# A change to a kernel

A Trainium2 kernel in raw Bass. Each change is traced through the code before it is run; then its result is given, and at the end why.

## The inputs

The reference program's inputs, by name, type and shape:

~~~text
x: float32 [8, 256, 512]
ctx_2048: float32 [8, 256, 512]
mask_BxS2_bk0: bool [8, 256]
L0_xattn_q_w: float32 [512, 512]
L0_xattn_q_b: float32 [512]
L0_xattn_k_w: float32 [512, 512]
L0_xattn_k_b: float32 [512]
L0_xattn_v_w: float32 [512, 512]
L0_xattn_v_b: float32 [512]
L0_xattn_k_img_w: float32 [512, 512]
L0_xattn_k_img_b: float32 [512]
L0_xattn_v_img_w: float32 [512, 512]
L0_xattn_v_img_b: float32 [512]
L0_xattn_o_w: float32 [512, 512]
L0_xattn_o_b: float32 [512]
L0_xattn_norm_q_w: float32 [512]
L0_xattn_norm_k_w: float32 [512]
L0_xattn_norm_k_img_w: float32 [512]
L0_ffn_gate_weight: float32 [64, 512]
L0_ffn_w_gate: float32 [64, 512, 192]
L0_ffn_w_up: float32 [64, 512, 192]
L0_ffn_w_down: float32 [64, 192, 512]
L1_ffn_gate_w: float32 [1408, 512]
L1_ffn_up_w: float32 [1408, 512]
L1_ffn_down_w: float32 [512, 1408]
L1_ffn_gate_s: float32 [1408]
L1_ffn_up_s: float32 [1408]
L1_ffn_down_s: float32 [512]
~~~

## The kernel

This version passes the check below. Parts that the changes do not touch are left out, as marked.

~~~python
from contextlib import ExitStack
import numpy as np
import concourse.bass as bass
from concourse import mybir
F32 = mybir.dt.float32
F32R = mybir.dt.float32r
F16 = mybir.dt.float16
I32 = mybir.dt.int32
U32 = mybir.dt.uint32
U8 = mybir.dt.uint8
ALU = mybir.AluOpType
ACT = mybir.ActivationFunctionType
AX = mybir.AxisListType
P = 128
B, S, D = 8, 256, 512
T = B * S
NT = T // P
TPB = S // P
DC = D // P
NH, HD = 16, 32
HG = P // HD
E, K, I = 64, 8, 192
NBLK = T * K // P + E
GB = 4
NTAB = NBLK + 2 * GB
IB = I - P
NWB = 3
WORDS, WORDS_AT = 3, (1, 9, 17, 25)
F, FC = 1408, 1408 // P
LN_EPS, RMS_EPS = 1e-5, 1e-6
LOW_BITS = 0xFFF
SLOT_TOP = 65536.0
class Steps:
    def __init__(self, nc, ctx, name, names, lag=4):
        self.sem, self.names, self.lag, self.at = ctx.enter_context(nc.semaphore(name)), names, lag, 0
    def start(self, eng):
        eng.sem_inc(self.sem, self.lag * len(self.names))
    def done(self, ins, name):
        assert self.names[self.at] == name, (self.names[self.at], name)
        self.at = (self.at + 1) % len(self.names)
        ins.then_inc(self.sem, 1)
    def value(self, unit, name):
        return (unit + self.lag) * len(self.names) + self.names.index(name) + 1
    def wait(self, eng, unit, name):
        eng.wait_ge(self.sem, self.value(unit, name))
def apart(eng, sem):
    eng.sem_inc(sem, 1)
class Chain:
    def __init__(self, nc, ctx, name, eng=None):
        self.sem, self.n, self.eng = ctx.enter_context(nc.semaphore(name)), 0, eng
    def __call__(self, ins):
# ... lines 52 to 206 stand in the diff
    slots = range(SLOTS + 5)
    with ExitStack() as ctx:
        sb = lambda name, shape, dt=F32: ctx.enter_context(nc.sbuf_tensor(name, shape, dt))
        ps = lambda name, shape, dt=F32: ctx.enter_context(nc.psum_tensor(name, shape, dt))
        low, tot, inv = [sb(n, [P, BUFS, PAIR, TPB]) for n in ("low", "tot", "inv")]
        prob = sb("prob", [P, BUFS, PAIR, TPB, S])
        probT = sb("probT", [P, 2, HG, TPB, S])
        pS = [ps(f"pS{i}", [P, PAIR, TPB, S]) for i in range(2)]
        pT = [ps(f"pT{j}", [P, TPB, S]) for j in range(PAIR)]
# ... lines 216 to 218 left out
        dveM, dveR = Steps(nc, ctx, "a_dveM", ["M"]), Steps(nc, ctx, "a_dveR", ["R"])
        dveT, actT = Steps(nc, ctx, "a_dveT", ["T0", "T1", "T2"]), Steps(nc, ctx, "a_actT", ["T3"])
        actE, actO = Steps(nc, ctx, "a_actE", ["E"]), Steps(nc, ctx, "a_actO", ["O"])
        poolN = Steps(nc, ctx, "a_poolN", ["N0", "N1"])
        zero, s_zero, s_rest = sb("zero", [P, D]), ctx.enter_context(nc.semaphore("a_zero")), ctx.enter_context(nc.semaphore("a_rest"))
        s_words = ctx.enter_context(nc.semaphore("a_words"))
        HIGHS, LOWS = range(8, 8 + DC), range(12, 12 + DC)
        s_wo, s_high = ctx.enter_context(nc.semaphore("a_wo")), ctx.enter_context(nc.semaphore("a_wo_high"))
        block = ctx.enter_context(nc.Block())
# ... lines 228 to 233 stand in the diff
                eng.dma_start(rest[n], zero[:, :]).then_inc(s_rest, 16)
            half = DC * F
            eng.dma_start(ffn_gu[:, 0:half], a["ffn_gT"].rearrange("p c f -> p (c f)")).then_inc(s_words, 16)
            eng.dma_start(ffn_gu[:, half:2 * half], a["ffn_uT"].rearrange("p c f -> p (c f)")).then_inc(s_words, 16)
            eng.dma_start(ffn_d, a["ffn_dT"].rearrange("p f d -> p (f d)")).then_inc(s_words, 16)
            eng.wait_ge(s_rest, 16 * (NBLK - T * K // P))
            eng.wait_ge(s_words, 48)
        def place_of(s):
            u, x = divmod(s, PAIRS)
            return u, x, u // DC, u % DC
        def turned(eng, u, j):
            if j < HG - 1:
                dveT.wait(eng, u, f"T{j}")
            else:
                actT.wait(eng, u, "T3")
        @block.tensor
        def _(eng):
            for x in (peS, peT, peO):
                x.start(eng)
            def scores(s):
                u, x, b, g = place_of(s)
                actE.wait(eng, s - 2, "E")
                for h in range(TPB):
                    for i in range(PAIR):
                        rows = bass.ts(x * PAIR + i, HD)
# ... lines 259 to 270 left out
            def products(u):
                b, g = u // DC, u % DC
                actO.wait(eng, u - 2, "O")
                for j in GH:
                    turned(eng, u, j)
                for kt in range(TPB):
                    for j in GH:
                        m = eng.matmul(pO[u % 2][bass.ts(j, HD), :], V[:, b * TPB + kt, g * P + j * HD:g * P + (j + 1) * HD],
                                       probT[:, u % 2, j, kt, :], start=kt == 0, stop=kt == TPB - 1)
                peO.done(m, "O")
# ... lines 281 to 288 left out
        def _(eng):
            for x in (dveM, dveR, dveT):
                x.start(eng)
            for s in slots:
# ... lines 293 to 302 left out
                if 0 <= c < SLOTS:
                    u, x, b, g = place_of(c)
                    for i in range(PAIR):
                        j = x * PAIR + i
                        if j < HG - 1:
                            peT.wait(eng, c, f"T{i}")
# ... lines 309 to 311 left out
        def _(eng):
            for x in (actE, actT, actO):
                x.start(eng)
            for s in slots:
                c = s - 3
                if 0 <= c < SLOTS and c % PAIRS == PAIRS - 1:
                    u, x, b, g = place_of(c)
                    peT.wait(eng, c, f"T{PAIR - 1}")
                    peO.wait(eng, u - 2, "O")
                    actT.done(eng.activation(probT[:, u % 2, HG - 1, :, :], pT[PAIR - 1][:, :, :], ACT.Copy), "T3")
                if s < SLOTS:
                    dveM.wait(eng, s, "M")
                    peT.wait(eng, s - BUFS, f"T{PAIR - 1}")
                    dveR.wait(eng, s - BUFS, "R")
                    for i in range(PAIR):
                        for h in range(TPB):
                            e = eng.activation(prob[:, s % BUFS, i, h, :], pS[s % 2][:, i, h, :], ACT.Exp, bias=low[:, s % BUFS, i, h:h + 1],
                                               scale=-1.0, accum_out=tot[:, s % BUFS, i, h:h + 1])
                    actE.done(e, "E")
                if s in HIGHS:
                    eng.wait_ge(s_wo, 16)
                    eng.activation(Wo[0][:, s - HIGHS[0], :], Wraw[:, s - HIGHS[0], :], ACT.Copy).then_inc(s_high, 1)
# ... lines 334 to 338 left out
        def _(eng):
            poolN.start(eng)
            eng.memset(zero[:, :], 0.0).then_inc(s_zero, 1)
            for s in range(SLOTS):
                dveR.wait(eng, s, "R")
                for i in range(PAIR):
                    w = prob[:, s % BUFS, i, :, :]
                    poolN.done(eng.tensor_tensor(w, w, inv[:, s % BUFS, i, :].unsqueeze(2).to_broadcast([P, TPB, S]), ALU.mult), f"N{i}")
                if s in LOWS:
                    c = s - LOWS[0]
                    eng.wait_ge(s_high, c + 1)
                    eng.tensor_tensor(Wo[1][:, c, :], Wraw[:, c, :], Wo[0][:, c, :].bitcast(F32), ALU.subtract)
# ... lines 351 to 357 left out
def route(nc, a, h_dram, X, qT, Wo, L, mask16, cum16, m8, ident):
    tiles, HBUF = range(NT), 4
    THREE = ((0, 0), (0, 1), (1, 0))
    with ExitStack() as ctx:
        sb = lambda name, shape, dt=F32: ctx.enter_context(nc.sbuf_tensor(name, shape, dt))
        ps = lambda name, shape, dt=F32: ctx.enter_context(nc.psum_tensor(name, shape, dt))
        sem = lambda name: ctx.enter_context(nc.semaphore(name))
        Wr = sb("router_w", [P, DC, E])
        oT = [sb(f"oT_{h}", [P, 2, DC, P], F32R) for h in ("high", "low")]
        h, hT = sb("h", [P, HBUF, D]), sb("hT", [P, 2, DC, P])
        stats, mv, lnp = sb("ln2_stats", [P, 2, 6]), sb("ln2_mv", [P, 2, 2]), sb("ln2_scale_shift", [P, 2, 2])
        minus_half, rest = sb("r_minus_half", [P, 1]), sb("rest", [P, E])
        po, ph, pl = [ps(f"po{i}", [P, D]) for i in range(2)], [ps(f"ph{i}", [P, D]) for i in range(2)], [ps(f"pl{i}", [P, E]) for i in range(2)]
        s_r, s_h, s_half, s_apart = sem("r_r"), [sem(f"r_h{i}") for i in range(HBUF)], sem("r_half"), sem("r_apart")
        peO, peH, peL = Steps(nc, ctx, "r_peO", ["o"]), Steps(nc, ctx, "r_peH", ["hT"]), Steps(nc, ctx, "r_peL", ["l"])
        dveO, dveX = Steps(nc, ctx, "r_dveO", ["oTl"]), Steps(nc, ctx, "r_dveX", ["x", "stats", "mv"])
        dveS = Steps(nc, ctx, "r_dveS", ["shift"])
# ... lines 375 to 377 left out
        block = ctx.enter_context(nc.Block())
        @block.sync
        def _(eng):
            eng.dma_start(Wr[:, :, :], a["router_wT"]).then_inc(s_r, 16)
            for t in tiles:
                actH.wait(eng, t, "h")
                eng.dma_start(h_dram[bass.ts(t, P), :], h[:, t % HBUF, :]).then_inc(s_h[t % HBUF], 16)
            for s in s_h:
                eng.wait_ge(s, 16 * NT // HBUF)
        @block.gpsimd
        def _(eng):
            pool.start(eng)
            eng.memset(minus_half[:, :], -0.5).then_inc(s_half, 1)
            eng.wait_ge(s_half, 1)
            for t in tiles:
                dveX.wait(eng, t, "mv")
                actH.wait(eng, t - 2, "h")
                pool.done(eng.tensor_scalar_add(lnp[:, t % 2, 0:1], mv[:, t % 2, 1:2], LN_EPS), "var")
                pool.wait(eng, t, "var")
                pool.done(eng.tensor_tensor(lnp[:, t % 2, 0:1], lnp[:, t % 2, 0:1], minus_half[:, :], ALU.pow), "rstd")
# ... lines 398 to 443 left out
            def turned(t):
                peH.wait(eng, t, "hT")
                peL.wait(eng, t - 2, "l")
                actT.done(eng.activation(hT[:, t % 2, :, :], ph[t % 2][:, :].rearrange("p (c n) -> p c n", c=DC), ACT.Copy), "hT")
# ... lines 448 to 463 left out
            def residual(t):
                peO.wait(eng, t, "o")
                dveX.done(eng.tensor_tensor(X[:, t, :], po[t % 2][:, :], X[:, t, :], ALU.add), "x")
                dveX.wait(eng, t, "x")
                apart(eng, s_apart)
                dveX.done(eng.bn_stats(stats[:, t % 2, :], X[:, t, :]), "stats")
                dveX.wait(eng, t, "stats")
                pool.wait(eng, t - 2, "var")
                dveS.wait(eng, t - 2, "shift")
                dveX.done(eng.bn_aggr(mv[:, t % 2, :], stats[:, t % 2, :]), "mv")
            def shift(t):
                pool.wait(eng, t, "rstd")
                dveS.done(eng.scalar_tensor_tensor(lnp[:, t % 2, 1:2], mv[:, t % 2, 0:1], -1.0, lnp[:, t % 2, 0:1], ALU.mult, ALU.mult), "shift")
# ... lines 477 to 515 left out
        sb = lambda name, shape, dt=F32: ctx.enter_context(nc.sbuf_tensor(name, shape, dt))
        ps = lambda name, shape, dt=F32: ctx.enter_context(nc.psum_tensor(name, shape, dt))
        sem = lambda name: ctx.enter_context(nc.semaphore(name))
        before, ones16 = sb("before", [P, P], F16), sb("ones16", [P, P], F16)
        nblk, one_e, end, first16 = sb("nblk", [P, E]), sb("one_e", [P, E]), sb("end", [P, E]), sb("first16", [P, E], F16)
        key, key8 = sb("key", [P, NT, E]), sb("key8", [P, NT, K])
        slot_f, blk_f, row_f, step = [sb(n, [P, NT, K]) for n in ("slot_f", "blk_f", "row_f", "step")]
# ... lines 523 to 537 left out
        s_tab, s_tab2, s_apart = sem("l_tab"), sem("l_tab2"), sem("l_apart")
        dveH, actH, peL = Steps(nc, ctx, "l_dveH", ["hot"]), Steps(nc, ctx, "l_actH", ["hot"]), Steps(nc, ctx, "l_peL", ["list"])
        block = ctx.enter_context(nc.Block())
# ... lines 541 to 566 left out
        def _(eng):
            peL.start(eng)
            eng.wait_ge(s_signs, 1)
            eng.matmul(pcnt[:, :], ones16[:, :], cum16[:, NT - 1, :], start=True, stop=True).then_inc(s_count, 1)
            for i in range(2):
                eng.matmul(prank[i][:, :], before[:, :], mask16[:, 8 * i:8 * i + 8, :], start=True, stop=False)
            eng.matmul(prank[0][:, E:8 * E], ones16[:, :], cum16[:, 0:7, :], start=False, stop=False)
            eng.matmul(prank[1][:, :], ones16[:, :], cum16[:, 7:15, :], start=False, stop=False)
            eng.wait_ge(s_first, 1)
            for i in range(2):
                eng.matmul(prank[i][:, :], ones16[:, :], first16[:, :].unsqueeze(1).to_broadcast([P, 8, E]),
                           start=False, stop=True).then_inc(s_slot, 1)
            for t in range(NT):
                dveH.wait(eng, t, "hot")
                actH.wait(eng, t, "hot")
                for k in range(K):
                    m = eng.matmul(plist[:, :], hotr[:, t % 2, k, :], hotb[:, t % 2, k, :], start=t == 0 and k == 0, stop=t == NT - 1 and k == K - 1)
                peL.done(m, "list")
# ... lines 585 to 605 left out
        def _(eng):
            for n in range(NWB):
                W.load(eng, n, n, W.s_landing[n])
            eng.dma_start(Wgu[:, :, :, :].rearrange("p n c f -> p (n c f)").bitcast(F32), ffn_gu).then_inc(s_ffn, 16)
            for n in range(NWB):
                W.landed(eng, W.s_landing[n], 1)
            for n in range(NWB, NWB + 2):
                W.raw_free(eng, n - NWB, s_apart)
                W.load(eng, n, n - NWB, W.s_landing[NWB])
                if n == NWB:
                    W.landed(eng, W.s_landing[NWB], 1)
            eng.wait_ge(s_tab, 1)
            eng.dma_start(tab_dram[0:P, :], tab[:, 0, :]).then_inc(s_tab2, 16)
            eng.dma_start(tab_dram[P:NTAB, :], tab[0:NTAB - P, 1, :]).then_inc(s_tab2, 16)
            eng.wait_ge(s_tab2, 32)
            eng.dma_start(blk_tab[0:1, :], tab_dram.rearrange("(o b) v -> o (b v)", o=1)).then_inc(s_tab2, 16)
            eng.wait_ge(s_tab2, 48)
# ... lines 623 to 691 left out
        sb = lambda name, shape, dt=F32: ctx.enter_context(nc.sbuf_tensor(name, shape, dt))
        sem = lambda name: ctx.enter_context(nc.semaphore(name))
        self.a = a
        self.raw_gu, self.raw_d = sb("raw_gu", [P, NWB * DC, 2 * I]), sb("raw_d", [P, NWB * 2, D])
        self.gu = [sb(f"wgu_{h}", [P, NWB * DC, 2 * I], F32R) for h in ("high", "low")]
        self.d = [sb(f"wd_{h}", [P, NWB * 2, D], F32R) for h in ("high", "low")]
# ... lines 698 to 708 left out
        at = bass.ds(buf * DC, DC)
# ... lines 710 to 712 left out
        at = bass.ds(buf * 2, 2)
# ... lines 714 to 716 left out
        at = bass.ds(buf * DC, DC)
# ... lines 718 to 720 left out
        at = bass.ds(buf * 2, 2)
        eng.tensor_tensor(self.d[1][:, at, :], self.raw_d[:, at, :], self.d[0][:, at, :].bitcast(F32), ALU.subtract).then_inc(self.s_low_d, 1)
    def raw_free(self, eng, n, s_apart):
        for low in (self.s_low_gu, self.s_low_d):
# ... lines 725 to 739 left out
        sb = lambda name, shape, dt=F32: ctx.enter_context(nc.sbuf_tensor(name, shape, dt))
        ps = lambda name, shape, dt=F32: ctx.enter_context(nc.psum_tensor(name, shape, dt))
        sem = lambda name: ctx.enter_context(nc.semaphore(name))
# ... lines 743 to 745 left out
        xg, xT = sb("xg", [P, GB, D], F32R), [sb(f"bxT{h}", [P, 2, DC, P], F32R) for h in "hl"]
        act_g, hid, hidTm, y = sb("act_g", [P, 2, I]), sb("hid", [P, 2, I]), sb("hidTm", [P, 2, 2, P], F32R), sb("y", [P, 2, D])
        px, pg, ph, py = [[ps(f"m_{n}{i}", [P, D]) for i in range(2)] for n in ("x", "g", "h", "y")]
        s_g, s_apart = [sem(f"m_g{u}") for u in range(GB)], sem("m_apart")
# ... lines 750 to 755 left out
        dveX, dveH, dveT = Steps(nc, ctx, "m_dveX", ["xTl"]), Steps(nc, ctx, "m_dveH", ["h"]), Steps(nc, ctx, "m_dveT", ["hTc", "hTl"])
        actX, actS = Steps(nc, ctx, "m_actX", ["xTh"]), Steps(nc, ctx, "m_actS", ["silu"])
# ... lines 758 to 760 left out
        block = ctx.enter_context(nc.Block())
# ... lines 762 to 765 left out
        def begun(eng, b, most=E - NWB):
# ... lines 767 to 903 left out
            def turned(b, u):
                actX.wait(eng, b, "xTh")
                peG.wait(eng, b - 2, "g")
                dveX.done(eng.tensor_tensor(xT[1][:, u % 2, :, :], px[u % 2][:, :].rearrange("p (c n) -> p c n", c=DC),
                                            xT[0][:, u % 2, :, :].bitcast(F32), ALU.subtract), "xTl")
# ... lines 909 to 963 left out
            def turned(b, u):
                peX.wait(eng, b, "xT")
                peG.wait(eng, b - 2, "g")
                actX.done(eng.activation(xT[0][:, u % 2, :, :], px[u % 2][:, :].rearrange("p (c n) -> p c n", c=DC), ACT.Copy), "xTh")
# ... lines 968 to 1006 left out
def finish(nc, a, out, y_dram, X, spares, spare, slot8, w8, Wgu, Wdn, ffn_d, low_bits, s_ffn, ident):
# ... lines 1008 to 1012 left out
    with ExitStack() as ctx:
        sb = lambda name, shape, dt=F32: ctx.enter_context(nc.sbuf_tensor(name, shape, dt))
        ps = lambda name, shape, dt=F32: ctx.enter_context(nc.psum_tensor(name, shape, dt))
        sem = lambda name: ctx.enter_context(nc.semaphore(name))
# ... lines 1017 to 1019 left out
        stats, mv, lnp = sb("n_stats", [P, TPB, 6]), sb("n_mv", [P, TPB, 2]), sb("n_lnp", [P, TPB, 2])
        stats4, mv4, lnp4 = sb("n_stats4", [P, TPB, 6]), sb("n_mv4", [P, TPB, 2]), sb("n_lnp4", [P, TPB, 2])
        xn = spare[0].rearrange("p (i d) -> p i d", i=TPB)
        x3T = spare[1].rearrange("p (i c n) -> p i c n", i=TPB, c=DC)
        x4T = [sb(f"x4T_{h}", [P, DC, S], F32R) for h in ("high", "low")]
        score, nmax, tot, inv = sb("score", [P, TPB, S]), sb("nmax", [P, TPB, 2]), sb("mtot", [P, TPB]), sb("minv", [P, TPB])
# ... lines 1026 to 1028 left out
        hT = [sb(f"hT_{h}", [P, FC, S], F32R) for h in ("high", "low")]
        ones, minus_half = sb("f_ones", [P, 1]), sb("minus_half", [P, TPB])
        odd_f, odd, exact = sb("odd_f", [P, D]), sb("odd", [P, 1]), sb("exact", [1, 1], I32)
        px, pgu, py = [[ps(f"f_{n}{i}", [P, D]) for i in range(2)] for n in ("x", "g", "y")]
        psc, ppT = ps("f_sc", [P, TPB, S]), ps("f_pT", [P, TPB, S])
        s_g, s_m, s_s, s_apart = [[sem(f"f_g{i}_{k}") for k in range(K)] for i in TI], sem("f_m"), sem("f_s"), sem("f_apart")
# ... lines 1035 to 1038 left out
        poolR, poolR4 = Steps(nc, ctx, "f_poolR", ["eps", "rstd"]), Steps(nc, ctx, "f_poolR4", ["eps4", "rstd4"])
# ... lines 1040 to 1042 left out
        dveC = Steps(nc, ctx, "f_dveC", ["neg"] + each("sc", "max", "nmax", "inv", "invv", "x", "st4", "mv4") + ["shift4"] + each("x4Tl"))
        dveH = Steps(nc, ctx, "f_dveH", [f"h{f}" for f in fs])
        dveY = Steps(nc, ctx, "f_dveY", [n for i in TI for n in (f"s{i}", f"o{i}")])
        actC = Steps(nc, ctx, "f_actC", each("n", "x3T", "e", "pT") + each("n4_", "x4Th"))
        actG, actH = Steps(nc, ctx, "f_actG", [f"g{f}" for f in fs]), Steps(nc, ctx, "f_actH", [f"h{f}" for f in fs])
        block = ctx.enter_context(nc.Block())
# ... lines 1049 to 1098 left out
                step.done(eng.tensor_scalar_add(ln[:, :, 0], m[:, :, 1], LN_EPS), "eps" + tag)
                step.wait(eng, b, "eps" + tag)
                step.done(eng.tensor_tensor(ln[:, :, 0], ln[:, :, 0], minus_half[:, :], ALU.pow), "rstd" + tag)
# ... lines 1102 to 1217 left out
        def _(eng):
# ... lines 1219 to 1230 left out
            def moments(b, step, tag, last, written, st, m):
                for i in TI:
                    written.wait(eng, b, last.format(i))
                    apart(eng, s_apart)
                    step.done(eng.bn_stats(st[:, i, :], X[:, b * TPB + i, :]), f"st{tag}{i}")
                for i in TI:
                    step.wait(eng, b, f"st{tag}{i}")
                    apart(eng, s_apart)
                    step.done(eng.bn_aggr(m[:, i, :], st[:, i, :]), f"mv{tag}{i}")
            def scales(b, step, rstd, tag, m, ln):
                rstd.wait(eng, b, "rstd" + tag)
                step.done(eng.scalar_tensor_tensor(ln[:, :, 1], m[:, :, 0], -1.0, ln[:, :, 0], ALU.mult, ALU.mult), "shift" + tag)
# ... lines 1243 to 1249 left out
            def maxima(b):
                dveC.wait(eng, b, "neg")
                peC.wait(eng, b, f"s{TPB - 1}")
                for i in TI:
                    actC.wait(eng, b - 1, f"e{i}")
                    dveC.done(eng.scalar_tensor_tensor(score[:, i, :], psc[:, i, :], D ** -0.5, neg[:, :], ALU.mult, ALU.add), f"sc{i}")
                for i in TI:
                    dveC.wait(eng, b, f"sc{i}")
                    dveC.done(eng.tensor_reduce(nmax[:, i, 0:1], score[:, i, :], axis=AX.X, op=ALU.max), f"max{i}")
                for i in TI:
                    dveC.wait(eng, b, f"max{i}")
                    dveC.done(eng.tensor_scalar_mul(nmax[:, i, 1:2], nmax[:, i, 0:1], -1.0), f"nmax{i}")
            def inverses(b):
                for i in TI:
                    actC.wait(eng, b, f"e{i}")
                    dveC.done(eng.reciprocal(inv[:, i:i + 1], tot[:, i:i + 1]), f"inv{i}")
                for i in TI:
                    dveC.wait(eng, b, f"inv{i}")
                    dveC.done(eng.tensor_tensor(inv[:, i:i + 1], inv[:, i:i + 1], valid[:, bass.ds(b, 1)], ALU.mult), f"invv{i}")
            def add_read(b):
                for i in TI:
                    dveC.wait(eng, b, f"invv{i}")
# ... lines 1272 to 1277 left out
            def low(b):
                for i in TI:
                    actC.wait(eng, b, f"x4Th{i}")
                    at = bass.ts(i, P)
# ... lines 1282 to 1290 left out
            def find_exact():
# ... lines 1292 to 1295 left out
                eng.sem_inc(s_odd, 1)
                eng.wait_ge(s_sum, 1)
                link(eng.tensor_scalar(exact[:, :], psc[0:1, 0, 0:1], 0.0, None, ALU.is_equal))
                eng.sem_inc(s_exact, 1)
            adds = [(i, k) for k in range(K) for i in TI]
            def add(b, which):
# ... lines 1302 to 1346 left out
        def _(eng):
            for x in (actC, actG, actH):
                x.start(eng)
            def norm(b, written, tag, ln, step):
                written.wait(eng, b, "shift" + tag)
# ... lines 1352 to 1365 left out
            def exps(b):
                for i in TI:
                    dveC.wait(eng, b, f"nmax{i}")
                    peC.wait(eng, b - 1, f"pT{i}")
                    dveC.wait(eng, b - 1, f"inv{i}")
# ... lines 1371 to 1382 left out
            def high(b, f):
# ... lines 1384 to 1407 left out
def build(nc, a, out):
    h_dram = nc.dram_tensor("h_rows", (T, D), F32).ap()
    y_dram = nc.dram_tensor("y_rows", (NBLK * P, D), F32).ap()
    tab_dram = nc.dram_tensor("block_table", (NTAB, 2), I32).ap()
    ffn_gu, ffn_d = nc.dram_tensor("ffn_gu_words", (P, 2 * DC * F), F32).ap(), nc.dram_tensor("ffn_d_words", (P, FC * D), F32).ap()
    with ExitStack() as ctx:
        sb = lambda name, shape, dt=F32, ctx=ctx: ctx.enter_context(nc.sbuf_tensor(name, shape, dt))
        X, ident = sb("X", [P, NT, D]), sb("ident", [P, P])
        slot8, w8 = sb("slot8", [P, NT, K], U32), sb("w8", [P, NT, K])
        blk_tok, endb, blk_tab = sb("blk_tok", [P, NTAB], U32), sb("endb", [P, E], I32), sb("blk_tab", [1, 2 * NTAB], I32)
        spares = sb("spares", [P, 2, NT * E])
        spare = [spares[:, i, :] for i in range(2)]
        L = spare[0].rearrange("p (t e) -> p t e", t=NT)
        mask16, cum16 = [spare[1].bitcast(F16).rearrange("p (n t e) -> p n t e", n=2, t=NT)[:, n, :, :] for n in range(2)]
        low_bits = sb("low_bits", [P, D], I32)
# ... lines 1423 to 1431 stand in the diff
        with ExitStack() as moe:
            W = ExpertWeights(nc, moe, a)
            place(nc, a, W, Wgu, ffn_gu, s_ffn, L, mask16, cum16, m8, slot8, w8, blk_tok, endb, blk_tab, tab_dram)
            experts(nc, h_dram, y_dram, W, Wgu, ffn_d, spares, low_bits, s_ffn, blk_tok, endb, blk_tab, ident)
        Wdn = sb("ffn_d", [P, FC, D], F32R)
        finish(nc, a, out, y_dram, X, spares, spare, slot8, w8, Wgu, Wdn, ffn_d, low_bits, s_ffn, ident)
def lay_out(i):
    f = {k: np.ascontiguousarray(v) for k, v in i.items()}
    chunks = lambda wT: np.ascontiguousarray(wT.reshape(-1, P, wT.shape[-1]).transpose(1, 0, 2))
    tok = f["ctx_2048"].reshape(NT, P, DC, P)
    mem = f["ctx_2048"].reshape(B, S, DC, P)
    down = f["L0_ffn_w_down"]
# ... lines 1444 to 1449 stand in the diff
        "router_wT": chunks(f["L0_ffn_gate_weight"].T),
        "exp_gu": np.ascontiguousarray(gu.reshape(E, DC, P, 2 * I).transpose(0, 2, 1, 3)),
        "exp_d": np.stack([down[:, 0:P], np.concatenate([down[:, P:I]] * 2, axis=1)], axis=2),
        "memT": np.ascontiguousarray(mem.transpose(3, 0, 2, 1)),
        "mem": chunks(f["ctx_2048"].reshape(T, D)),
        "mask": f["mask_BxS2_bk0"],
        "ffn_gT": chunks(f["L1_ffn_gate_w"].T),
        "ffn_uT": chunks(f["L1_ffn_up_w"].T),
# ... lines 1458 to 1472 left out
~~~

## The check

Each version is built for the chip and then run in the instruction-level simulator with its race detector on. The run must end, and the outputs must be finite and agree with the reference within bounds. A version can fail by a data race, a semaphore race, a deadlock, NaN or inf, wrong values, a read of memory that it has not written, or a refusal by the build. The simulator fills memory that was never written with NaN and refuses most reads of bytes that still belong to an earlier tile.

## Change 1, to the kernel above

~~~diff
--- before.py
+++ after.py
@@ -52,155 +52,274 @@
         self.n += 1
         ins.then_inc(self.sem, 1)
         self.eng.wait_ge(self.sem, self.n)
-def project(nc, x_in, ctxT_in, wT_in, rows_in, X, qT, kT, V, ident):
+def project(nc, x_in, xT_in, ctxT_in, wT_in, rows_in, X, qT, kT, V, ident, scratch, spare_row):
+    LAG, TURN = 2, 3
+    tiles, CBUF = range(NT), 2
+    ORDER = (1, 2, 0)
     with ExitStack() as ctx:
         sb = lambda name, shape, dt=F32: ctx.enter_context(nc.sbuf_tensor(name, shape, dt))
         ps = lambda name, shape, dt=F32: ctx.enter_context(nc.psum_tensor(name, shape, dt))
         sem = lambda name: ctx.enter_context(nc.semaphore(name))
-        W = sb("proj_w", [P, 3, DC, D])
-        rows = sb("proj_rows", [P, 6, D])
-        ctxT = sb("ctxT", [P, 2, DC, P])
-        stats, mv = sb("ln1_stats", [P, NT, 6]), sb("ln1_mv", [P, NT, 2])
-        lnp = sb("ln1_scale_shift", [P, NT, 2])
-        rstd, shift = lnp[:, :, 0], lnp[:, :, 1]
-        xn, xnT = sb("xn", [P, 2, D]), sb("xnT", [P, 2, DC, P])
-        xc, lnc = sb("xc", [P, D]), sb("ln1_col", [P, 2])
-        kb, qb, kn, qn, sq = sb("kb", [P, D]), sb("qb", [P, D]), sb("kn", [P, D]), sb("qn", [P, D]), sb("sq", [P, D])
+        with ExitStack() as arriving:
+            raw_w, raw_c, raw_x = [arriving.enter_context(nc.sbuf_tensor(f"raw_{n}", [P, k, DC, w], F32)) for n, k, w in (("w", 3, D), ("c", CBUF, P), ("x", 1, P))]
+        Wl, cl, xl = [sb(f"low_{n}", [P, k, DC, w], F32R) for n, k, w in (("w", 3, D), ("c", CBUF, P), ("x", 1, P))]
+        Wh, ch, xh = [sb(f"high_{n}", [P, k, DC, w], F32R) for n, k, w in (("w", 3, D), ("c", CBUF, P), ("x", 1, P))]
+        kn, qn, q_row, k_row = [scratch[i // 2][:, (i % 2) * D:(i % 2 + 1) * D] for i in range(4)]
+        v_row, w_row, o_row = sb("v_row", [P, D]), sb("w_row", [P, D]), spare_row
+        stats, mv, rstd = sb("ln1_stats", [P, 2, 6]), sb("ln1_mv", [P, 2, 2]), sb("ln1_scale", [P, NT])
         kms, qms, krs, qrs = sb("kms", [P, 2]), sb("qms", [P, 2]), sb("krs", [P, 1]), sb("qrs", [P, 1])
-        pxT, pk, pq, pv, pkT, pqT = [ps(n, [P, D]) for n in ("pxT", "pk", "pq", "pv", "pkT", "pqT")]
-        s_x, s_w, s_rows, s_id = [sem(f"p_x{n}") for n in range(4)], [sem(f"p_w{i}") for i in range(3)], sem("p_rows"), sem("p_id")
-        s_c = [sem(f"p_c{i}") for i in range(2)]
-        s_apart = sem("p_apart")
-        eps, s_eps = sb("rms_eps", [P, 1]), sem("p_eps")
-        s_mv, s_sd, s_ln = sem("p_mv"), sem("p_sd"), sem("p_ln")
-        pe = Steps(nc, ctx, "p_pe", ["xT", "k", "q", "v", "kT", "qT"])
-        dve = Steps(nc, ctx, "p_dve", ["xT", "kb", "qb", "kr", "kn", "qr", "qn", "vb"])
-        act = Steps(nc, ctx, "p_act", ["ksq", "ksd", "qsq", "qsd", "kT", "qT"])
-        pool = Steps(nc, ctx, "p_pool", ["xc", "lnc", "xn", "xb"])
+        eps, minus_half, mean_w = sb("rms_eps", [P, 1]), sb("p_minus_half", [P, 1]), sb("mean_w", [P, P])
+        pk, pv, pkT, pqT = [ps(n, [P, D]) for n in ("pk", "pv", "pkT", "pqT")]
+        pq, squares = [ps(f"pq{i}", [P, D]) for i in range(2)], ps("squares", [P, D])
+        s_w = [[sem(f"p_w{i}_{c}") for c in range(DC)] for i in range(3)]
+        s_x, s_xT, s_c = [sem(f"p_x{n}") for n in range(NT // 4)], [sem(f"p_xT{i}") for i in range(2)], [sem(f"p_c{i}") for i in range(CBUF)]
+        s_rows, s_id, s_mean_w, s_eps, s_apart = sem("p_rows"), sem("p_id"), sem("p_mean_w"), sem("p_eps"), sem("p_apart")
+        s_high, s_low, s_mean, s_centred, s_qw = sem("p_w_high"), sem("p_w_low"), sem("p_mean"), sem("p_centred"), sem("p_qw")
+        peK, peV, peQ = [Steps(nc, ctx, "p_pe" + n, [n]) for n in "kvq"]
+        peKT, peQT = [Steps(nc, ctx, "p_pe" + n, [n]) for n in ("kT", "qT")]
+        dveC, dveX, dveV = Steps(nc, ctx, "p_dveC", ["low"]), Steps(nc, ctx, "p_dveX", ["low"]), Steps(nc, ctx, "p_dveV", ["vb"])
+        dveK, dveQ = Steps(nc, ctx, "p_dveK", ["kb", "kr"]), Steps(nc, ctx, "p_dveQ", ["qb", "qr", "qn"])
+        dveS = Steps(nc, ctx, "p_dveS", ["stats", "mv"])
+        actC, actX = Steps(nc, ctx, "p_actC", ["high"]), Steps(nc, ctx, "p_actX", ["high"])
+        actK, actQ = Steps(nc, ctx, "p_actK", ["sq", "sd", "kn"]), Steps(nc, ctx, "p_actQ", ["sq", "sd"])
+        actKT, actQT = Steps(nc, ctx, "p_actKT", ["kT"]), Steps(nc, ctx, "p_actQT", ["qT"])
+        poolR = Steps(nc, ctx, "p_poolR", ["var", "rstd"])
         block = ctx.enter_context(nc.Block())
+        x_at = lambda t, own, other: own[:, 0, :, :] if t < NT - 1 else other[:, NT % CBUF, :, :]
+        by_chunk = lambda psum: psum[:, :].rearrange("p (c n) -> p c n", c=DC)
         @block.sync
         def _(eng):
-            for n in range(4):
+            def context(t):
+                peV.wait(eng, t - CBUF, "v")
+                eng.dma_start(raw_c[:, t % CBUF, :, :], ctxT_in[t, :, :, :]).then_inc(s_c[t % CBUF], 16)
+            def tokens(t):
+                if t < NT - 1:
+                    peQ.wait(eng, t - 1, "q")
+                else:
+                    peV.wait(eng, t - 1, "v")
+                eng.dma_start(x_at(t, raw_x, raw_c), xT_in[t, :, :, :]).then_inc(s_xT[t // (NT - 1)], 16)
+            def residual(n):
                 eng.dma_start(X[:, 4 * n:4 * n + 4, :],
                               x_in.rearrange("(n t p) d -> n p t d", p=P, t=4)[n]).then_inc(s_x[n], 16)
-            eng.dma_start(W[:, 1, :, :], wT_in[1]).then_inc(s_w[1], 16)
-            with eng.Fori(0, NT // 2) as i:
-                for par in range(2):
-                    t = i * 2 + par
-                    pe.wait(eng, t - 2, "v")
-                    eng.dma_start(ctxT[:, par, :, :], ctxT_in[t, :, :, :]).then_inc(s_c[par], 16)
-        @block.scalar
-        def _(eng):
-            act.start(eng)
-            eng.dma_start(W[:, 0, :, :], wT_in[0]).then_inc(s_w[0], 16)
-            eng.dma_start(rows[:, :, :], rows_in[0:6, :].unsqueeze(0).to_broadcast([P, 6, D])).then_inc(s_rows, 16)
-            eng.dma_start(W[:, 2, :, :], wT_in[2]).then_inc(s_w[2], 16)
-            eng.wait_ge(s_mv, 1)
-            eng.activation(rstd, mv[:, :, 1], ACT.Sqrt).then_inc(s_sd, 1)
-            eng.wait_ge(s_eps, 1)
-            with eng.Fori(0, NT) as t:
-                for x, psum, sbuf in (("k", kb, kms), ("q", qb, qms)):
-                    dve.wait(eng, t, x + "b")
-                    if x == "k":
-                        dve.wait(eng, t - 1, "kr")
-                        dve.wait(eng, t - 1, "qr")
-                    act.done(eng.activation(sq[:, :], psum[:, :], ACT.Square, accum_out=sbuf[:, 0:1]), x + "sq")
-                    act.wait(eng, t, x + "sq")
-                    act.done(eng.activation(sbuf[:, 1:2], sbuf[:, 0:1], ACT.Sqrt, bias=eps[:, 0:1], scale=1.0 / D), x + "sd")
-                for x, psum, dst in (("k", pkT, kT), ("q", pqT, qT)):
-                    pe.wait(eng, t, x + "T")
-                    act.done(eng.activation(dst[:, :, bass.ts(t, P)], psum[:, :].rearrange("p (c n) -> p c n", c=DC),
-                                            ACT.Copy), x + "T")
+            context(0)
+            for c in range(DC):
+                eng.dma_start(raw_w[:, 2, c, :], wT_in[2][:, c, :]).then_inc(s_w[2][c], 16)
+            context(1)
+            residual(0)
+            for t in tiles:
+                if t + CBUF < NT:
+                    context(t + CBUF)
+                if t % 4 == 1 and t + 3 < NT:
+                    residual(t // 4 + 1)
+                if t < NT - 1:
+                    tokens(t)
+                if t == NT - 3:
+                    tokens(NT - 1)
         @block.gpsimd
         def _(eng):
-            pool.start(eng)
+            poolR.start(eng)
+            eng.memset(mean_w[:, :], 1.0 / D).then_inc(s_mean_w, 1)
             eng.memset(ident[:, :], 0.0).then_inc(s_id, 1)
             eng.wait_ge(s_id, 1)
             eng.affine_select(out=ident[:, :], in_=ident[:, :], compare_op=ALU.not_equal, fill=1.0, base=0,
                               pattern=[[-1, P]], channel_multiplier=1).then_inc(s_id, 1)
-            eng.wait_ge(s_ln, 1)
-            eng.wait_ge(s_rows, 16)
-            with eng.Fori(0, NT // 2) as i:
-                for par in range(2):
-                    t = i * 2 + par
-                    pool.wait(eng, t - 1, "xb")
-                    pool.done(eng.tensor_copy(xc[:, :], X[:, t, :]), "xc")
-                    pool.done(eng.tensor_copy(lnc[:, :], lnp[:, t, :]), "lnc")
-                    pool.wait(eng, t, "lnc")
-                    pe.wait(eng, t - 2, "xT")
-                    apart(eng, s_apart)
-                    pool.done(eng.tensor_scalar(xn[:, par, :], xc[:, :], lnc[:, 0:1], lnc[:, 1:2], ALU.mult, ALU.add), "xn")
-                    pool.done(eng.tensor_tensor(X[:, t, :], xc[:, :], rows[:, 5, :], ALU.add), "xb")
+            eng.memset(minus_half[:, :], -0.5).then_inc(s_eps, 1)
+            eng.memset(eps[:, :], RMS_EPS).then_inc(s_eps, 1)
+            eng.wait_ge(s_eps, 2)
+            eng.wait_ge(s_rows, 96)
+            for t in tiles:
+                dveS.wait(eng, t, "mv")
+                poolR.done(eng.tensor_scalar_add(rstd[:, t:t + 1], mv[:, t % 2, 1:2], LN_EPS), "var")
+                poolR.wait(eng, t, "var")
+                poolR.done(eng.tensor_tensor(rstd[:, t:t + 1], rstd[:, t:t + 1], minus_half[:, :], ALU.pow), "rstd")
+                eng.tensor_tensor(X[:, t, :], X[:, t, :], o_row, ALU.add)
         @block.tensor
         def _(eng):
-            pe.start(eng)
-            eng.wait_ge(s_id, 2)
-            for s in s_w:
-                eng.wait_ge(s, 16)
-            with eng.Fori(0, NT // 2) as i:
-                for par in range(2):
-                    t = i * 2 + par
-                    pool.wait(eng, t, "xn")
-                    dve.wait(eng, t - 1, "xT")
+            for x in (peK, peV, peQ, peKT, peQT):
+                x.start(eng)
+            def products(psum, high, low, w, first, ready):
+                for c in range(DC):
+                    if first:
+                        eng.wait_ge(s_low, ORDER.index(w) * DC + c + 1)
+                    for n, r in enumerate((Wh, Wl)):
+                        eng.matmul(psum[:, :], high[:, c, :], r[:, w, c, :], start=c == 0 and n == 0, stop=False)
+                ready()
+                for c in range(DC):
+                    m = eng.matmul(psum[:, :], low[:, c, :], Wh[:, w, c, :], start=False, stop=c == DC - 1)
+                return m
+            def k(t):
+                actC.wait(eng, t, "high")
+                actK.wait(eng, t - 1, "kn")
+                peK.done(products(pk, ch[:, t % CBUF, :, :], cl[:, t % CBUF, :, :], 1, t == 0, lambda: dveC.wait(eng, t, "low")), "k")
+            def v(t):
+                dveV.wait(eng, t - 1, "vb")
+                peV.done(products(pv, ch[:, t % CBUF, :, :], cl[:, t % CBUF, :, :], 2, t == 0, lambda: None), "v")
+            def q(t):
+                actX.wait(eng, t, "high")
+                dveQ.wait(eng, t - 2, "qn")
+                peQ.done(products(pq[t % 2], x_at(t, xh, ch), x_at(t, xl, cl), 0, t == 0, lambda: dveX.wait(eng, t, "low")), "q")
+            def turn_k(t):
+                actK.wait(eng, t, "kn")
+                actKT.wait(eng, t - 1, "kT")
+                for c in range(DC):
+                    m = eng.transpose(pkT[:, bass.ts(c, P)], kn[:, bass.ts(c, P)], ident[:, :])
+                peKT.done(m, "kT")
+            def turn_q(t):
+                dveQ.wait(eng, t, "qn")
+                actQT.wait(eng, t - 1, "qT")
+                for c in range(DC):
+                    m = eng.transpose(pqT[:, bass.ts(c, P)], qn[:, bass.ts(c, P)], ident[:, :])
+                peQT.done(m, "qT")
+            for s in range(NT):
+                k(s)
+                if s >= TURN:
+                    turn_q(s - TURN)
+                v(s)
+                if s == 0:
+                    eng.wait_ge(s_mean_w, 1)
                     for c in range(DC):
-                        m = eng.transpose(pxT[:, bass.ts(c, P)], xn[:, par, bass.ts(c, P)], ident[:, :])
-                    pe.done(m, "xT")
-                    eng.wait_ge(s_c[par], 16 * (i + 1))
-                    for x, psum, lhs, w, free in (("k", pk, ctxT, 1, "kb"), ("q", pq, xnT, 0, "qb"), ("v", pv, ctxT, 2, "vb")):
-                        if x == "q":
-                            dve.wait(eng, t, "xT")
-                        dve.wait(eng, t - 1, free)
-                        for c in range(DC):
-                            m = eng.matmul(psum[:, :], lhs[:, par, c, :], W[:, w, c, :], start=c == 0, stop=c == DC - 1)
-                        pe.done(m, x)
-                    for x, psum, src in (("k", pkT, kn), ("q", pqT, qn)):
-                        dve.wait(eng, t, x + "n")
-                        act.wait(eng, t - 1, x + "T")
-                        for c in range(DC):
-                            m = eng.transpose(psum[:, bass.ts(c, P)], src[:, bass.ts(c, P)], ident[:, :])
-                        pe.done(m, x + "T")
+                        eng.wait_ge(s_w[0][c], 16)
+                        m = eng.matmul(pq[1][:, :], mean_w[:, :], raw_w[:, 0, c, :], start=c == 0, stop=c == DC - 1)
+                    m.then_inc(s_mean, 1)
+                    eng.wait_ge(s_id, 2)
+                turn_k(s)
+                if s >= LAG:
+                    q(s - LAG)
+            q(NT - 2)
+            turn_q(NT - 3)
+            q(NT - 1)
+            turn_q(NT - 2)
+            turn_q(NT - 1)
+        @block.scalar
+        def _(eng):
+            for x in (actC, actX, actK, actQ, actKT, actQT):
+                x.start(eng)
+            for w in (1, 0):
+                for c in range(DC):
+                    eng.dma_start(raw_w[:, w, c, :], wT_in[w][:, c, :]).then_inc(s_w[w][c], 16)
+                if w == 1:
+                    for i, row in enumerate((q_row, w_row[:, :], k_row, qn, v_row[:, :], o_row)):
+                        eng.dma_start(row, rows_in[i:i + 1, :].to_broadcast([P, D])).then_inc(s_rows, 16)
+            def context(t):
+                eng.wait_ge(s_c[t % CBUF], 16 * (t // CBUF + 1))
+                actC.done(eng.activation(ch[:, t % CBUF, :, :], raw_c[:, t % CBUF, :, :], ACT.Copy), "high")
+            def tokens(t):
+                eng.wait_ge(s_xT[t // (NT - 1)], 16 * (t % (NT - 1) + 1))
+                actX.done(eng.activation(x_at(t, xh, ch), x_at(t, raw_x, raw_c), ACT.Copy), "high")
+            def weights(w, ready):
+                for c in range(DC):
+                    ready(c)
+                    eng.activation(Wh[:, w, c, :], raw_w[:, w, c, :], ACT.Copy).then_inc(s_high, 1)
+            def deviation(step, t, written, name, x, m):
+                written.wait(eng, t, name)
+                step.done(eng.activation(squares[:, :], x, ACT.Square, accum_out=m[:, 0:1]), "sq")
+                step.wait(eng, t, "sq")
+                step.done(eng.activation(m[:, 1:2], m[:, 0:1], ACT.Sqrt, bias=eps[:, 0:1], scale=1.0 / D), "sd")
+            def turned(step, t, pe, name, dst, psum):
+                pe.wait(eng, t, name)
+                step.done(eng.activation(dst[:, :, bass.ts(t, P)], by_chunk(psum), ACT.Copy), name)
+            context(0)
+            for w in (1, 2):
+                weights(w, lambda c, w=w: eng.wait_ge(s_w[w][c], 16))
+            eng.wait_ge(s_eps, 2)
+            for s in range(NT + TURN):
+                if s >= TURN:
+                    deviation(actQ, s - TURN, dveQ, "qb", pq[(s - TURN) % 2][:, :], qms)
+                if s == NT:
+                    tokens(NT - 2)
+                    tokens(NT - 1)
+                if s >= TURN:
+                    turned(actQT, s - TURN, peQT, "qT", qT, pqT)
+                if s < NT:
+                    deviation(actK, s, dveK, "kb", pk[:, :], kms)
+                if LAG <= s < NT:
+                    tokens(s - LAG)
+                if s < NT:
+                    dveK.wait(eng, s, "kr")
+                    peKT.wait(eng, s - 1, "kT")
+                    actK.done(eng.activation(kn, pk[:, :], ACT.Copy, scale=krs[:, 0:1]), "kn")
+                if s == 0:
+                    weights(0, lambda c: eng.wait_ge(s_centred, c + 1))
+                if s + 1 < NT:
+                    context(s + 1)
+                if s < NT:
+                    turned(actKT, s, peKT, "kT", kT, pkT)
         @block.vector
         def _(eng):
-            dve.start(eng)
-            link = Chain(nc, ctx, "p_link", eng)
-            for t in range(NT):
-                if t % 4 == 0:
-                    eng.wait_ge(s_x[t // 4], 16)
-                    apart(eng, s_apart)
-                last = eng.bn_stats(stats[:, t, :], X[:, t, :])
-            link(last)
-            for t in range(NT):
-                last = eng.bn_aggr(mv[:, t, :], stats[:, t, :])
-            link(last)
-            link(eng.tensor_scalar_add(mv[:, :, 1], mv[:, :, 1], LN_EPS))
-            eng.sem_inc(s_mv, 1)
-            eng.wait_ge(s_sd, 1)
-            link(eng.reciprocal(rstd, rstd))
-            eng.scalar_tensor_tensor(shift, mv[:, :, 0], -1.0, rstd, ALU.mult, ALU.mult).then_inc(s_ln, 1)
-            eng.wait_ge(s_rows, 16)
-            link(eng.tensor_scalar_mul(rows[:, 3, :], rows[:, 3, :], -HD ** -0.5))
-            link(eng.memset(eps[:, :], RMS_EPS))
-            eng.sem_inc(s_eps, 1)
-            with eng.Fori(0, NT // 2) as i:
-                for par in range(2):
-                    t = i * 2 + par
-                    pe.wait(eng, t, "xT")
-                    pe.wait(eng, t - 2, "q")
-                    dve.done(eng.tensor_copy(xnT[:, par, :, :], pxT[:, :].rearrange("p (c n) -> p c n", c=DC)), "xT")
-                    for x, psum, dst, bias in (("k", pk, kb, 2), ("q", pq, qb, 0)):
-                        pe.wait(eng, t, x)
-                        act.wait(eng, t - 1, x + "sq")
-                        dve.done(eng.tensor_tensor(dst[:, :], psum[:, :], rows[:, bias, :], ALU.add), x + "b")
-                    for x, src, root, inv, dst, w in (("k", kb, kms, krs, kn, 3), ("q", qb, qms, qrs, qn, 1)):
-                        act.wait(eng, t, x + "sd")
-                        dve.done(eng.reciprocal(inv[:, :], root[:, 1:2]), x + "r")
-                        dve.wait(eng, t, x + "r")
-                        pe.wait(eng, t - 1, x + "T")
-                        dve.done(eng.scalar_tensor_tensor(dst[:, :], src[:, :], inv[:, 0:1], rows[:, w, :],
-                                                          ALU.mult, ALU.mult), x + "n")
-                    pe.wait(eng, t, "v")
-                    dve.done(eng.tensor_tensor(V[:, t, :], pv[:, :], rows[:, 4, :], ALU.add), "vb")
-def attend(nc, a, qT, kT, V, Wraw, Wo, ident, y_dram, ffn_gu, ffn_d):
+            for x in (dveC, dveX, dveV, dveK, dveQ, dveS):
+                x.start(eng)
+            def context(t):
+                actC.wait(eng, t, "high")
+                dveC.done(eng.tensor_tensor(cl[:, t % CBUF, :, :], raw_c[:, t % CBUF, :, :], ch[:, t % CBUF, :, :].bitcast(F32), ALU.subtract), "low")
+            def tokens(t):
+                actX.wait(eng, t, "high")
+                dveX.done(eng.tensor_tensor(x_at(t, xl, cl), x_at(t, raw_x, raw_c), x_at(t, xh, ch).bitcast(F32), ALU.subtract), "low")
+            def weights(w):
+                for c in range(DC):
+                    eng.wait_ge(s_high, ORDER.index(w) * DC + c + 1)
+                    eng.tensor_tensor(Wl[:, w, c, :], raw_w[:, w, c, :], Wh[:, w, c, :].bitcast(F32), ALU.subtract).then_inc(s_low, 1)
+            def centred():
+                eng.wait_ge(s_mean, 1)
+                for c in range(DC):
+                    at = raw_w[:, 0, c, :]
+                    eng.tensor_tensor(at, at, pq[1][:, :], ALU.subtract).then_inc(s_centred, 1)
+            def k_bias(t):
+                peK.wait(eng, t, "k")
+                dveK.done(eng.tensor_tensor(pk[:, :], pk[:, :], k_row, ALU.add), "kb")
+            def k_scale(t):
+                actK.wait(eng, t, "sd")
+                dveK.done(eng.reciprocal(krs[:, :], kms[:, 1:2]), "kr")
+            def v_bias(t):
+                peV.wait(eng, t, "v")
+                dveV.done(eng.tensor_tensor(V[:, t, :], pv[:, :], v_row[:, :], ALU.add), "vb")
+            def q_scaled(t):
+                peQ.wait(eng, t, "q")
+                poolR.wait(eng, t, "rstd")
+                dveQ.done(eng.scalar_tensor_tensor(pq[t % 2][:, :], pq[t % 2][:, :], rstd[:, t:t + 1], q_row, ALU.mult, ALU.add), "qb")
+            def q_normed(t):
+                actQ.wait(eng, t, "sd")
+                dveQ.done(eng.reciprocal(qrs[:, :], qms[:, 1:2]), "qr")
+                dveQ.wait(eng, t, "qr")
+                peQT.wait(eng, t - 1, "qT")
+                dveQ.done(eng.scalar_tensor_tensor(qn, pq[t % 2][:, :], qrs[:, 0:1], w_row[:, :], ALU.mult, ALU.mult), "qn")
+            def moments(t):
+                eng.wait_ge(s_x[t // 4], 16)
+                apart(eng, s_apart)
+                dveS.done(eng.bn_stats(stats[:, t % 2, :], X[:, t, :]), "stats")
+                dveS.wait(eng, t, "stats")
+                poolR.wait(eng, t - 2, "var")
+                apart(eng, s_apart)
+                dveS.done(eng.bn_aggr(mv[:, t % 2, :], stats[:, t % 2, :]), "mv")
+            context(0)
+            weights(1)
+            weights(2)
+            eng.wait_ge(s_rows, 96)
+            for s in range(NT + TURN):
+                if s >= TURN:
+                    q_scaled(s - TURN)
+                    q_normed(s - TURN)
+                if s < NT:
+                    k_bias(s)
+                    k_scale(s)
+                if s == 0:
+                    eng.scalar_tensor_tensor(w_row[:, :], qn, -HD ** -0.5, w_row[:, :], ALU.mult, ALU.mult).then_inc(s_qw, 1)
+                    centred()
+                if LAG <= s < NT:
+                    tokens(s - LAG)
+                if s == NT:
+                    tokens(NT - 2)
+                    tokens(NT - 1)
+                if s < NT:
+                    v_bias(s)
+                if s == 0:
+                    weights(0)
+                    eng.wait_ge(s_qw, 1)
+                if s + 1 < NT:
+                    context(s + 1)
+                if 1 <= s <= NT:
+                    moments(s - 1)
+    return [s_qw, s_mean, s_centred] + [x.sem for x in (peK, peV, peQ, peKT, peQT, dveC, dveX, dveV, dveK, dveQ, dveS, actC, actX, actK, actQ, actKT, actQT, poolR)]
+def attend(nc, a, used_up, qT, kT, V, Wraw, Wo, ident, y_dram, ffn_gu, ffn_d):
     GH, PAIR, UNITS = range(HG), 2, B * DC
     PAIRS = HG // PAIR
     SLOTS, BUFS = UNITS * PAIRS, 4
@@ -228,6 +347,8 @@
         @block.sync
         def _(eng):
             eng.dma_start(Wraw[:, :, :], a["attn_wT"][3]).then_inc(s_wo, 16)
+            for s in used_up:
+                eng.sem_clear(s)
             rest = y_dram.rearrange("(n p) d -> n p d", p=P)[T * K // P:NBLK]
             eng.wait_ge(s_zero, 1)
             for n in range(NBLK - T * K // P):
@@ -1423,9 +1544,9 @@
         m8 = low_bits[:, 0:NT * K].bitcast(F32).rearrange("p (t k) -> p t k", t=NT)
         with ExitStack() as first:
             qT, kT, V = sb("qT", [P, DC, T], ctx=first), sb("kT", [P, DC, T], ctx=first), sb("V", [P, NT, D], ctx=first)
-            project(nc, a["x"], a["ctxT"], a["attn_wT"], a["rows"], X, qT, kT, V, ident)
+            used_up = project(nc, a["x"], a["xT"], a["ctxT"], a["attn_wT"], a["rows"], X, qT, kT, V, ident, spare, low_bits[:, :].bitcast(F32))
             Wraw, Wo = sb("wo_raw", [P, DC, D], ctx=first), [sb(f"wo_{h}", [P, DC, D], F32R, ctx=first) for h in ("high", "low")]
-            attend(nc, a, qT, kT, V, Wraw, Wo, ident, y_dram, ffn_gu, ffn_d)
+            attend(nc, a, used_up, qT, kT, V, Wraw, Wo, ident, y_dram, ffn_gu, ffn_d)
             route(nc, a, h_dram, X, qT, Wo, L, mask16, cum16, m8, ident)
         Wgu = sb("ffn_gu", [P, 2, DC, F], F32R)
         s_ffn = ctx.enter_context(nc.semaphore("s_ffn"))
@@ -1444,6 +1565,7 @@
     gu = np.concatenate([f["L0_ffn_w_gate"], f["L0_ffn_w_up"]], axis=2)
     return {
         "x": f["x"].reshape(T, D),
+        "xT": np.ascontiguousarray(f["x"].reshape(NT, P, DC, P).transpose(0, 3, 2, 1)),
         "ctxT": np.ascontiguousarray(tok.transpose(0, 3, 2, 1)),
         "attn_wT": np.stack([chunks(f["L0_xattn_" + n + "_w"].T) for n in ("q", "k_img", "v_img", "o")]),
         "rows": np.stack([f["L0_xattn_" + n] for n in ("q_b", "norm_q_w", "k_img_b", "norm_k_img_w", "v_img_b", "o_b")]),
~~~

### Trace

1. Hunks, in order.
- `project` is rewritten. SBUF: `raw_w/raw_c/raw_x` are opened in an inner `arriving` stack that closes at once, then `low_*` and `high_*` (F32R). `kn, qn, q_row, k_row` lie in `spares`; `o_row` lies in `low_bits`. PSUM: `pk, pv, pkT, pqT, pq[2], squares`. Semaphores: 30 plain ones and 18 Steps.
- It returns 21 semaphores as `used_up`. `attend` takes that list, and its sync engine clears each one.
- `build` passes `a["xT"]`, `spare` and the bitcast `low_bits`.
- `lay_out` adds `"xT"`.

2. Space. Outer tensors in bytes: X 32768, ident 512, slot8 and w8 1024, blk_tok 800, endb 256, blk_tab 1600, spares 8192, low_bits 2048, qT/kT/V 98304; sum 145504. Project: low 24576+4096+2048 = 30720, high the same, v_row and w_row 4096, mean_w 512; sum 66048. The nine small tensors are 160 bytes, 352 if each is padded to 32. The total is at most 211904. The Trainium skill's SBUF page gives about 208 KiB usable, 212992. It fits by about 1 KiB. PSUM takes 7 of 8 banks.

3. Does closing `arriving` early break anything? The bytes of `raw_*` go free, and `low_*` has the same three shapes in the same order, so a stack allocator puts `Wl` on `raw_w`, `cl` on `raw_c` and `xl` on `raw_x`. Then `Wl[c] = raw_w[c] - Wh[c]` is elementwise in place at equal addresses. Later reads of `raw_w[w,c]` after that write: none. The mean matmul and `centred` read `raw_w[:, 0]`, but `weights(0)` on the vector engine comes after `centred()`. Closed, given that placement.

4. Context ring. `context(t)` on sync waits `peV(t-2)`, value t+3. That increment follows the `k(t-2)` and `v(t-2)` matmuls, which read `ch` of that slot after `actC` "high" and `cl` after `dveC` "low". So DMA, `ch` and `cl` all reuse the slot safely. First trip: peV(-2) asks 3, the start gave 4. On `s_c[0]`, the DMA of t=2 is issued after t=0 has landed, so a wait of 32 has one way to be met.

5. Token ring. `tokens(t)` waits `peQ(t-1)` and covers both raw_x/xl and xh, because the scalar engine writes `xh` only after `s_xT`. For t=15 `x_at` gives slot 0 of the context buffers; its last user is context 14, and sync waits `peV(14)`. Semaphore index 15//15=1, value 16*(0+1)=16. For t=14: index 0, value 240. Sync issues 15 before 14; 15 needs v(14) only, 14 needs q(13). No overlap.

6. Does the loop wedge? At s=0: PE runs k(0) once the vector engine's `context(0)` and `weights(1)` are done; v(0) follows `weights(2)`. The vector engine does kb(0), kr(0), w_row, then waits `s_mean`. PE reaches the mean matmul after v(0), and its `dveV.wait(-1)` is already met. kn(0) needs kr(0) only. The scalar engine then waits `s_centred`, supplied; the vector engine's `weights(0)` waits `s_high` 9..12, supplied.
Middle s=5: PE k(5) needs context 5, loaded after v(3); turn_q(2) needs qn(2), which needs sd(2), first on the scalar engine at s=5, after qb(2), first on the vector engine, after q(2) from PE s=4. q(3) needs tokens 3, issued after q(2). Closed.
Tail s=16: scalar does deviation q(13), tokens 14 and 15, then waits qT(13). PE does q(14), turn_q(13), q(15). q(15) wants qn(13), done at vector s=16. Token 14's DMA wants q(13), at PE s=15. s=17 and 18 drain units 14 and 15. No cycle.

7. PSUM sharing. `pk`: PE writes, vector adds in place after "k", scalar squares after "kb" and copies after "kr"; k(t+1) waits `actK(t,"kn")`. `pq[t%2]`: q(t) waits qn(t-2), which follows "sd". `pq[1]` also holds the mean: q(1) comes after q(0), which waited `s_low` 12, and that increment follows `s_high` 12 and `s_centred` 4. `squares` is written by the scalar engine only, each write followed by a wait on "sq". Every vector instruction here has one PSUM input at most, as the PSUM page requires. GpSimd operands are all SBUF.

8. Small operands. `krs` is rewritten after k(t+1), hence after kn(t). `kms[:,1]` is rewritten after the scalar engine waited "kr". `qms` is rewritten after qb(t+1), behind the vector engine's wait on "qr". `mv` slot: `poolR.wait(t-2,"var")`. `stats` slot t: the wait for "stats" of t-1 already counts mv(t-2). `rstd[t]` on GpSimd waits "var" before the pow. `X + o_row` follows "mv", so bn_stats has read X.

9. Rows. Six DMAs, 96 in total, and both readers of the rows wait 96. `qn` first holds the k norm weight; it is read into `w_row` at s=0, `s_qw` is waited on before first use, and `qn` is overwritten only at s=3. Folding the k weight and -HD^-0.5 into the q side leaves the dot products equal. Subtracting the column mean from Wq replaces subtracting the token mean, and rstd is applied in `q_scaled` before the bias; the values agree.

10. Residual DMAs: n=0 early, then at t=1, 5, 9 for n=1..3. `moments(4)` at s=5 waits `s_x[1]`. All four arrive.

11. Is `activation(kn, pk, ACT.Copy, scale=krs)` legal? The ScalarE page gives scale as an immediate or a [128,1] pointer. Nothing there forbids it for Copy.

12. `eng.sem_clear(s)` in `attend`. Does a clear meet a live wait? The project block is over by then; the increments and waits of those 21 lie inside it. The hazard would be `attend` owning the same numbers. Allocation order in project: 12+4+2+2+5 = 25, `s_high` and `s_low` make 27, then `s_mean, s_centred, s_qw` and the 18 Steps. The list is exactly the last 21, while attend needs about 15. With lowest-number reuse they do not meet; with another order they could. The allocator's code is not printed, so the step stays open as a risk.

13. Weighing. Every printed buffer reuse closes on a wait, no cycle appears, and space fits narrowly. The riskiest new access is the load of token 15 into the context slot that aliases `cl`, closed by `peV.wait(eng, t - 1, "v")`. The remaining doubts are the clears in `attend` and the aliasing placement. The forecast is a pass.

Verdict before the run: it passes the check (chance of passing: 71 in 100).

### Result

The version passed the check. It also gave the right result on a Trainium2 chip.

## Why change 1 passed

A near version deadlocked:

~~~text
DeadlockException: Deadlock detected!
simulate(): machine quiescent with 20 timeline(s) still parked — deadlock:
  core 0 I-1079: parked on SemWait { wait: SyncWait { sync_type: semaphore, id: 141, ant_name: Some("p_actX"), wait_mode: sem_ge_imm, wait_value: Some(19), wait_reg: None }, receive_overhead_ns: 12 }
  core 0 I-123: parked on SemWait { wait: SyncWait { sync_type: semaphore, id: 131, ant_name: Some("p_peq"), wait_mode: sem_ge_imm, wait_value: Some(19), wait_reg: None }, receive_overhead_ns: 0 }
[cut]
~~~

From that version to this one (the hunks that bear on the fault; 10 others are left out):

~~~diff
--- before.py
+++ after.py
@@ -93,6 +94,9 @@
                 eng.dma_start(raw_c[:, t % CBUF, :, :], ctxT_in[t, :, :, :]).then_inc(s_c[t % CBUF], 16)
             def tokens(t):
-                peQ.wait(eng, t - 1, "q")
-                eng.dma_start(raw_x[:, 0, :, :], xT_in[t, :, :, :]).then_inc(s_xT, 16)
+                if t < NT - 1:
+                    peQ.wait(eng, t - 1, "q")
+                else:
+                    peV.wait(eng, t - 1, "v")
+                eng.dma_start(x_at(t, raw_x, raw_c), xT_in[t, :, :, :]).then_inc(s_xT[t // (NT - 1)], 16)
             def residual(n):
                 eng.dma_start(X[:, 4 * n:4 * n + 4, :],
@@ -219,8 +226,12 @@
                 if s >= TURN:
                     deviation(actQ, s - TURN, dveQ, "qb", pq[(s - TURN) % 2][:, :], qms)
+                if s == NT:
+                    tokens(NT - 2)
+                    tokens(NT - 1)
+                if s >= TURN:
                     turned(actQT, s - TURN, peQT, "qT", qT, pqT)
                 if s < NT:
                     deviation(actK, s, dveK, "kb", pk[:, :], kms)
-                if LAG <= s < NT + LAG:
+                if LAG <= s < NT:
                     tokens(s - LAG)
                 if s < NT:
~~~

The tail is where it could most easily have broken. After its loop the PE runs `q(NT - 2)` before `turn_q(NT - 3)`: q(14) needs token 14's high half, and the transpose of unit 13 comes later. The scalar engine at s=16 therefore has to run `tokens(NT - 2)` before `turned(actQT, s - TURN, peQT, "qT", qT, pqT)`, which waits for that transpose. The line `if s == NT:` ahead of `turned` does this.

The near version ran `tokens(s - LAG)` under `LAG <= s < NT + LAG`, after `turned`. With the PE's tail as printed above, the scalar engine then waits for qT(13), the PE waits in q(14) for `actX` of unit 14, and neither moves.

With one name and lag 4, a Steps value is unit + 5, so 19 is unit 14. The wait on `p_actX` 19 is q(14) on the PE or `tokens(14)` on the vector engine; which one is I-1079 is not printed. The wait on `p_peq` 19 is likely the sync engine's old `peQ.wait(eng, t - 1, "q")` for token 15, a victim. The scalar engine's own wait, by this account on `peQT` (`p_peqT`) at 18, is not among the printed lines.

The deciding rule, that each engine meets its waits in program order, comes from the code. Token 15's own slot is extra room; the reorder without it was not run.

The trace in hindsight. The forecast was right. Step 6 decided it: "deviation q(13), tokens 14 and 15, then waits qT(13)" is the order that the near version lacked, and it put q(14) before turn_q(13) on the PE. Step 13 named the load of token 15 as the riskiest access; it is closed, but the tail order was the sharper risk.

Recounted: 211904 bytes of about 208 KiB, 7 banks, 30 plain semaphores and 18 Steps, 240 for token 14.

Step 3 rested on a guess about where `low_*` is placed, and step 12 on semaphore numbering and an estimate of attend's count. The run shows both harmless in the simulator, and the chip's right result agrees; neither proves the allocator's rule.

To carry over. When a software pipeline's loop is drained by hand-written tail calls on one engine, write out the last trips of every engine in program order and check that no engine waits for a later product before it issues what the earlier product needs.
